# A change to a kernel

A Trainium2 kernel in Tile for eight cores. Each change is traced through the code before it is run; then its result is given, and at the end why.

## The inputs

From the reference program:

~~~python
kernel_name = 'mk_adj_preln_d2_adj_r2_d45499'
_drawn_inputs = setup_float32
def setup_float32(seed: int=0):
    np.random.seed(seed)
    _w = jnp.asarray
    def _rec_inputs():
        import jax
        import jax.numpy as jnp
        _gk = jax.random.key(0)
        x = -8.776e-05 + 1 * jax.random.normal(jax.random.fold_in(_gk, 1), (10000, 128), jnp.float32)
        _a = jax.random.bernoulli(jax.random.fold_in(_gk, 2), 0.0016, (10000, 10000))
        _a = jnp.logical_or(_a, jnp.eye(10000, dtype=bool))
        _af = _a.astype(jnp.float32)
        _af = _af * jax.random.uniform(jax.random.fold_in(_gk, 3), (10000, 10000), jnp.float32, 0.05, 1)
        adj = _af
        return (x, adj)
    x, adj = _rec_inputs()
    def _L0_gnn_setup():
        import jax, jax.numpy as jnp
        import numpy as np
        N_USER = 10000
        N_ITEM = 10000
        HID = 128
        key = jax.random.key(0)
        k1, k2, k3, k4, k5, k6, k7 = jax.random.split(key, 7)
        scale = 1.0 / np.sqrt(HID)
        return {'user_feat': jax.random.normal(k1, (N_USER, HID), dtype=jnp.float32), 'item_feat': jax.random.normal(k2, (N_ITEM, HID), dtype=jnp.float32), 'adj': jax.random.uniform(k3, (N_USER, N_ITEM), dtype=jnp.float32), 'W_item': jax.random.uniform(k4, (HID, HID), dtype=jnp.float32, minval=-scale, maxval=scale), 'b_item': jax.random.uniform(k5, (HID,), dtype=jnp.float32, minval=-scale, maxval=scale), 'W_user': jax.random.uniform(k6, (HID, HID), dtype=jnp.float32, minval=-scale, maxval=scale), 'b_user': jax.random.uniform(k7, (HID,), dtype=jnp.float32, minval=-scale, maxval=scale)}
    _L0_gnn_all = _L0_gnn_setup()
    _L0_gnn_in = {k: v for k, v in _L0_gnn_all.items() if k in ('item_feat', 'W_item', 'b_item', 'W_user', 'b_user')}
    del _L0_gnn_all
    def _L1_gnn_setup():
        import jax, jax.numpy as jnp
        import numpy as np
        key = jax.random.key(0)
        k1, k2, k3, k4 = jax.random.split(key, 4)
        N, F_in, F_out = (4096, 128, 128)
        x = jax.random.normal(k1, (N, F_in), dtype=jnp.float32)
        adj = jax.random.uniform(k2, (N, N), dtype=jnp.float32)
        lim = 1.0 / np.sqrt(F_in)
        W = jax.random.uniform(k3, (F_out, F_in), dtype=jnp.float32, minval=-lim, maxval=lim)
        b = jax.random.uniform(k4, (F_out,), dtype=jnp.float32, minval=-lim, maxval=lim)
        return {'x': x, 'adj': adj, 'W': W, 'b': b}
    _L1_gnn_all = _L1_gnn_setup()
    _L1_gnn_in = {k: v for k, v in _L1_gnn_all.items() if k in ('W', 'b')}
    del _L1_gnn_all
    return {'x': x, 'adj': adj, 'L0_gnn_item_feat': _L0_gnn_in['item_feat'], 'L0_gnn_W_item': _L0_gnn_in['W_item'], 'L0_gnn_b_item': _L0_gnn_in['b_item'], 'L0_gnn_W_user': _L0_gnn_in['W_user'], 'L0_gnn_b_user': _L0_gnn_in['b_user'], 'L1_gnn_W': _L1_gnn_in['W'], 'L1_gnn_b': _L1_gnn_in['b']}
def setup_float32(seed=0):
    import zlib
    import numpy as np
    out = dict(_drawn_inputs(seed))
    spreads = {}
    factors = {}
    for name, (base, spread) in spreads.items():
        noise = np.random.default_rng([zlib.crc32(name.encode()), seed]).standard_normal(out[name].shape)
        drawn = base * np.exp(spread * noise) if base else spread * noise
        out[name] = jnp.asarray(drawn.astype(out[name].dtype))
    for name, factor in factors.items():
        out[name] = (out[name] * factor).astype(out[name].dtype)
    return out
def setup_inputs():
    return {k: jnp.asarray(v).astype(jnp.bfloat16) for k, v in setup_float32(0).items()}
~~~

## The kernel

This version passes the check below.

~~~python
import contextlib
from concourse import mybir
from concourse.kernels.custom_comms.operand import get_peer_info
from concourse.libnrt import PhysicalAddress, logical_to_physical_core_id
from concourse.masks import make_identity
BF16 = mybir.dt.bfloat16
F32 = mybir.dt.float32
U32 = mybir.dt.uint32
ACT = mybir.ActivationFunctionType
ALU = mybir.AluOpType
F = 128
RP = 1250
G = 10
NROW = [128] * 9 + [98]
NK = [8] * 9 + [7]
EPS = 1e-5
GROUPS = [list(range(8))]
BANKS = [[0, 1, 2, 3], [4, 5, 6, 7], [8, 9]]
SEQ = [9, 0, 1, 2, 3, 4, 5, 6, 7, 8]
ORDER = [9, 0, 4, 1, 5, 2, 6, 3, 8, 7]
CHUNKS = [(0, 1), (2, 3), (4,), (5, 6), (7, 8), (9,)]
N_BIG = 23
EARLY = [0, 9, 9, 9, 9, 9, 12, 16, 99, 0]
AHEAD = [0, 4, 4, 4, 4, 4, 0, 0, 10, 0]
FILL = [0] + [1] * 9
MID = [5, 2, 4, 6, 6, 5, 6, 5, 0, 5]
SUMS = 4
LOOPS = 3
FREE = 7
HOLD = [0, 0, 1, 6, 5, 7, 6, 6, 99, 0]
BEFORE = 17
LAG = [1] * 10
SURE = [9] + [1] * 9
N_SMALL = 14
IN_FLIGHT = 5
def input_shard_spec():
    rows = ("core_a", "core_b", "hbm")
    return {"x": (rows, None), "adj": (rows, None)}
def to_rank0(arm):
    chip = arm.logical - arm.logical % 8
    def core(rank):
        return PhysicalAddress.from_phys(logical_to_physical_core_id(chip + rank, arm.node_id_4), node_id=arm.pa.node_id)
    peers = sum(bin(get_peer_info(core(r), core(0)).peer_dma_mask).count("1") for r in range(1, 8))
    return arm.logical % 8, get_peer_info(arm.pa, core(0)), peers
def kernel(tc, ins, outs):
    nc = tc.nc
    x, adj, item = ins["x"], ins["adj"], ins["L0_gnn_item_feat"]
    ov = outs[0].rearrange("(r n) f -> r n f", r=8)
    mine = [nc.dram_tensor(f"mine{g}", [16, NK[g] * F], BF16) for g in range(G)]
    land = [nc.dram_tensor(f"land{g}", [7, n, F], BF16) for g, n in enumerate(NROW)]
    with (
        tc.sbuf_pool(name="const", bufs=1) as cp,
        tc.sbuf_pool(name="adjb", bufs=N_BIG) as apb,
        tc.sbuf_pool(name="adjs", bufs=N_SMALL) as aps,
        tc.sbuf_pool(name="stage", bufs=3) as sp,
        tc.sbuf_pool(name="work", bufs=2) as wp,
        tc.psum_pool(name="acc0", bufs=2) as pa0,
        tc.psum_pool(name="acc1", bufs=1) as pa1,
        tc.psum_pool(name="psm", bufs=1) as psm,
    ):
        sup = cp.tile([128, 79, F], BF16, name="sup")
        itm = cp.tile([128, 79, F + 2], BF16, name="itm")
        with contextlib.ExitStack() as es:
            es.enter_context(tc.manual_schedule())
            flight = []
            def load(g, h):
                t = sp.tile([128, 4, 2, 640], BF16, name="stg")
                lo, w = 640 * h, 640 - 30 * h
                base = 128 * g
                n = NROW[g]
                full = n // 32
                if n < 128:
                    nc.vector.memset(t[:, 3, :, :].bitcast(U32), 0)
                av = adj[base:base + 32 * full, :].rearrange("(b r) (q s c) -> q r b s c", b=full, q=4, s=2)
                for q in range(4):
                    for z in range(2):
                        d = nc.sync.dma_start(out=t[32 * q:32 * q + 32, 0:full, z, 0:w], in_=av[q][:, :, z, lo:lo + w])
                        flight.append(d.ins)
                        if g != SEQ[0] and len(flight) > IN_FLIGHT:
                            tc.add_manual_dep(
                                d.ins, flight[-1 - IN_FLIGHT].name,
                                mybir.DependencyInfo(mybir.DependencyClass.Sync, mybir.DependencyReason.DATA),
                                reason="loads in flight")
                if n < 128:
                    few = t[:, 3, :, :].rearrange("(q r) s w -> r q s w", q=4)
                    aw = adj[base + 96:base + n, :].rearrange("r (q s c) -> r q s c", q=4, s=2)
                    for r in range(n - 96):
                        nc.gpsimd.dma_start(out=few[r][:, :, 0:w], in_=aw[r][:, :, lo:lo + w])
                return t
            def new_tiles():
                return [(apb if len(c) > 1 else aps).tile([128, 4 * len(c), 128], U32,
                                                          name="adjB" if len(c) > 1 else "adjS") for c in CHUNKS]
            def flip(t, tiles, j, b, n):
                m = 32 * b
                c = CHUNKS[j]
                off = 64 * c[0] - 320 * (j // 3)
                u = t[:, b:b + n, :, :].bitcast(U32)
                if j in (2, 5):
                    w = 4 if j == 2 else 3
                    nc.vector.transpose(
                        tiles[j][:, 0:w, m:m + 32 * n].rearrange("p t (b m) -> p b t m", b=n),
                        u[:, :, :, off:off + 16 * w].rearrange("p b s (c t) -> p b t s c", t=w))
                    if j == 5:
                        nc.vector.transpose(
                            tiles[5][:, 3, :].bitcast(BF16)[:, m:m + 32 * n].rearrange("p (b m) -> p b m", b=n),
                            t[:, b:b + n, :, 594:610])
                else:
                    for i in range(n):
                        nc.vector.transpose(
                            tiles[j][:, :, m + 32 * i:m + 32 * i + 32],
                            u[:, i, :, off:off + 128].rearrange("p s (g c t) -> p g t s c", g=2, c=16, t=4))
            def lhs(tiles, k):
                if k == 78:
                    return tiles[5][:, 3, :].bitcast(BF16)[:, 0:128]
                c, i = k // 8, k % 8
                j = next(j for j, cc_ in enumerate(CHUNKS) if c in cc_)
                b = 4 * (c - CHUNKS[j][0]) + i // 2
                return tiles[j][:, b, :].bitcast(BF16).rearrange("p (m e) -> p m e", e=2)[:, :, i % 2]
            def slots(cols):
                return [k for c in cols for k in range(8 * c, 8 * c + NK[c])]
            adjT = {}
            iv = item.rearrange("(r o) f -> r o f", r=8)
            def load_item(g, eng):
                k = 8 if g < 9 else 6
                eng.dma_start(
                    out=sup[:, 8 * g:8 * g + k, :],
                    in_=iv[:, 128 * g:128 * g + 16 * k, :].rearrange("r (c k) f -> r c (k f)", k=k))
            xt = cp.tile([128, G, F], BF16, name="xt")
            nc.gpsimd.memset(xt[:, 9, :], 0.0)
            xs = cp.tile([128, G, F], F32, name="xs")
            pairs = xs[:, 0:4, :].bitcast(BF16)
            sel = xs[:, 4:6, :].rearrange("p a f -> p (a f)").bitcast(BF16).rearrange(
                "p (h e j i) -> p h e j i", h=2, e=2, i=2)
            nc.vector.memset(xs[:, 4:6, :], 0.0)
            nc.scalar.dma_start(out=pairs, in_=x[0:1024, :].rearrange("(a q e) f -> q a (e f)", q=128, e=2))
            nc.scalar.dma_start(out=xt[:, 8, :], in_=x[1024:1152, :])
            nc.scalar.dma_start(out=xt[0:98, 9, :], in_=x[1152:1250, :])
            st0 = [load(SEQ[0], 0)]
            ident = cp.tile([128, 128], BF16, name="ident")
            make_identity(nc, ident[:])
            ones = cp.tile([128, 128], BF16, name="ones")
            nc.gpsimd.memset(ones[:], 1.0 / 128)
            epst = cp.tile([128, 1], F32, name="epst")
            nc.gpsimd.memset(epst[:], EPS)
            root = cp.tile([128, 1], F32, name="root")
            nc.scalar.activation(root[:], epst[:], ACT.Sqrt, bias=epst[:])
            wld, bias, rows = {}, {}, {}
            def load_w(wn, spare):
                wld[wn] = wp.tile([128, 128], BF16, name=spare)
                nc.gpsimd.dma_start(out=wld[wn][:], in_=ins[wn][:, :])
            def load_b(bn, spare):
                t = wp.tile([128, F], BF16, name=spare)
                nc.gpsimd.dma_start(out=t[0:1, :], in_=ins[bn].rearrange("(o f) -> o f", o=1)[:, :])
                rows[bn] = t
            for wn, spare in (("L0_gnn_W_user", "ag"), ("L0_gnn_W_item", "agT"), ("L1_gnn_W", "dg")):
                load_w(wn, spare)
            for bn, spare in (("L0_gnn_b_user", "hr"), ("L0_gnn_b_item", "sd"), ("L1_gnn_b", "hT")):
                load_b(bn, spare)
            for g in range(5):
                load_item(g, nc.sync)
            st0.append(load(SEQ[0], 1))
            for g in range(5, G):
                load_item(g, nc.sync)
            nc.sync.dma_start(out=sup[:, 78, :], in_=iv[:, 1234:1250, :])
            zero = cp.tile([128, 512], BF16, name="zero")
            nc.gpsimd.memset(zero[:], 0.0)
            nc.gpsimd.dma_start(out=mine[9][0:14, 6 * F:7 * F], in_=zero[0:14, 0:F])
            def transposed(src, dst):
                pt = psm.tile([128, 128], BF16, name="ptr")
                nc.tensor.transpose(pt[:], src, ident[:])
                nc.scalar.copy(dst, pt[:])
            for e in range(2):
                nc.vector.tensor_copy(sel[:, :, e, :, e], ident[:].rearrange("p (h j) -> p h j", h=2))
            for i in range(2):
                px = psm.tile([128, 4, F], F32, name="ps")
                for j in range(4):
                    a, h = divmod(4 * i + j, 2)
                    for e in range(2):
                        nc.tensor.matmul(px[:, j, :], sel[:, h, e, :, :].rearrange("p j i -> p (j i)"),
                                         pairs[:, a, e * F:(e + 1) * F], start=(e == 0), stop=(e == 1))
                nc.scalar.copy(xt[:, 4 * i:4 * i + 4, :], px[:])
            wT = {}
            for wn in wld:
                wT[wn] = cp.tile([128, 128], BF16, name=f"T{wn}")
                transposed(wld[wn][:], wT[wn][:])
            acc1 = [pa1.tile([128, len(b), F], F32, name=f"accb{i}") for i, b in enumerate(BANKS)]
            slot = {g: (acc1[i], j) for i, b in enumerate(BANKS) for j, g in enumerate(b)}
            for i, b in enumerate(BANKS):
                nc.tensor.matmul(acc1[i][:].rearrange("p j f -> p (j f)"), zero[:, 0:128], zero[:, 0:128 * len(b)],
                                 start=True, stop=True, skip_group_check=True)
            nc.vector.memset(itm[:, 0:78, F:F + 2], 1.0)
            tiles = new_tiles()
            adjT[SEQ[0]] = tiles
            def copy_item(g, copy=nc.vector.tensor_copy):
                k = 8 if g < 9 else 6
                copy(itm[:, 8 * g:8 * g + k, 0:F], sup[:, 8 * g:8 * g + k, :])
            mv0 = cp.tile([128, G, 2], F32, name="mv0")
            rs0 = cp.tile([128, G], F32, name="rs0")
            nm0 = cp.tile([128, G], F32, name="nm0")
            def stats(lo, hi):
                for g in range(lo, hi):
                    st = wp.tile([128, 6], F32, name="bst")
                    nc.vector.bn_stats(st[:], xt[:, g, :])
                    nc.vector.bn_aggr(mv0[:, g, :], st[:])
            def roots(lo, hi):
                nc.scalar.activation(rs0[:, lo:hi], mv0[:, lo:hi, 1], ACT.Sqrt, bias=epst[:])
            def scales(lo, hi):
                nc.vector.reciprocal(rs0[:, lo:hi], rs0[:, lo:hi])
                nc.vector.scalar_tensor_tensor(nm0[:, lo:hi], mv0[:, lo:hi, 0], -1.0, rs0[:, lo:hi],
                                               ALU.mult, ALU.mult)
            first = ((8, G), (0, 4))
            for lo, hi in first:
                stats(lo, hi)
                roots(lo, hi)
            pb = psm.tile([128, 4, F], F32, name="ps")
            for i, bn in enumerate(rows):
                bias[bn] = cp.tile([128, F], BF16, name=f"B{bn}")
                nc.tensor.matmul(pb[:, i, :], ones[0:1, :], rows[bn][0:1, :], start=True, stop=True)
                nc.scalar.activation(bias[bn][:], pb[:, i, :], ACT.Copy, scale=128.0)
            def flips(g, halves):
                return [(flip, (halves[j // 3], adjT[g], j, b, 4 if j in (2, 5) else 1))
                        for j in range(6) for b in ((0,) if j in (2, 5) else range(4))]
            fl = flips(SEQ[0], st0)
            def take(seq, n):
                for _ in range(min(n, len(seq))):
                    f, a = seq.pop(0)
                    f(*a)
            valid = cp.tile([128, 1], F32, name="valid")
            nc.vector.tensor_reduce(valid[:], ident[:].rearrange("p (a b) -> p a b", b=16)[:, :, 14:16],
                                    mybir.AxisListType.XY, ALU.add)
            nc.vector.tensor_copy(itm[:, 78, F:F + 1], valid[:])
            take(fl, 4)
            for lo, hi in first:
                scales(lo, hi)
            copy_item(0)
            take(fl, 4)
            copy_item(1)
            take(fl, 1)
            for g in range(2, 5):
                copy_item(g)
            take(fl, 9)
            copy_item(8)
            copy_item(9)
            nc.vector.tensor_scalar(itm[:, 78, 0:F], sup[:, 78, :], valid[:], None, ALU.mult)
            def layer0_mm(g, acc, cols):
                for k in slots(cols):
                    nc.tensor.matmul(acc[:], lhs(adjT[g], k), itm[:, k, 0:F + 1], start=(k == 0), stop=(k == 78))
            done = set()
            def layer1(r, c):
                bank, j = slot[r]
                done.add((r, c))
                for k in slots([c]):
                    if r == 9:
                        nc.tensor.matmul(bank[:, j, 0:98], sup[:, k, :], lhs(adjT[r], k)[:, 0:98],
                                         start=False, stop=(k == 78), skip_group_check=True)
                    else:
                        nc.tensor.matmul(bank[:, j, :], lhs(adjT[r], k), sup[:, k, :],
                                         start=False, stop=(k == 78), skip_group_check=True)
            dis = cp.tile([128, G], F32, name="dis")
            def warm(n):
                for _ in range(n):
                    nc.tensor.matmul(acc1[1][:].rearrange("p j f -> p (j f)"), zero[:, 0:128], zero[:, :],
                                     start=False, stop=False, skip_group_check=True)
            user = cp.tile([128, G, F], BF16, name="user")
            def user_act(lo, hi):
                for g in range(lo, hi):
                    nc.scalar.activation(user[:, g, :], xt[:, g, :], ACT.Relu, bias=nm0[:, g:g + 1], scale=rs0[:, g:g + 1])
            def user_t(lo, hi):
                pt = psm.tile([128, 4, 128], BF16, name="ptr")
                for i in range(hi - lo):
                    nc.tensor.transpose(pt[:, i, :], user[:, lo + i, :], ident[:])
                t = wp.tile([128, 4, 128], BF16, name="hTu", bufs=1)
                nc.scalar.copy(t[:, 0:hi - lo, :], pt[:, 0:hi - lo, :])
                return t
            def user_mm(t, lo, hi):
                pu = psm.tile([128, 4, F], F32, name="py")
                for i in range(hi - lo):
                    nc.tensor.matmul(pu[:, i, :], ones[:], bias["L0_gnn_b_user"][:], start=True, stop=False)
                    nc.tensor.matmul(pu[:, i, :], t[:, i, :], wT["L0_gnn_W_user"][:], start=False, stop=True)
                nc.scalar.copy(user[:, lo:hi, :], pu[:, 0:hi - lo, :])
            user_act(8, G)
            warm(6)
            ut = user_t(8, G)
            user_act(0, 4)
            for g in range(5, 8):
                copy_item(g, nc.scalar.copy)
            acc = pa0.tile([128, F + 1], F32, name="acc")
            layer0_mm(SEQ[0], acc, range(5))
            user_mm(ut, 8, G)
            layer0_mm(SEQ[0], acc, range(5, G))
            def self_loop(step, g, sd):
                if step < LOOPS:
                    bank, j = slot[g]
                    if g == 9:
                        nc.tensor.matmul(bank[:, j, 0:98], sd[:], ident[:, 0:98],
                                         start=False, stop=False, skip_group_check=True)
                    else:
                        nc.tensor.matmul(bank[:, j, :], ident[:], sd[:], start=False, stop=False, skip_group_check=True)
                    return
                nc.vector.scalar_tensor_tensor(xs[:, g, :], sd[:], dis[:, g:g + 1], xs[:, g, :], ALU.mult, ALU.add)
            pend = []
            def scratch():
                t = wp.tile([128, 4, 128], BF16, name="hTu", bufs=1)
                return t[:, :, :].rearrange("p a b -> p (a b)")[:, 0:2 * F].bitcast(F32)
            exchange = contextlib.ExitStack()
            cc = exchange.enter_context(tc.collective(replica_groups=GROUPS, shared_outs=[sup[:]], sems=G))
            last = None
            for step, g in enumerate(SEQ):
                fl = []
                if step > 0:
                    acc = nxt
                if step + 1 < G:
                    nxt = pa0.tile([128, F + 1], F32, name="acc")
                if step + 1 < G:
                    after = SEQ[step + 1]
                    s0, s1 = last or (load(after, 0), load(after, 1))
                    adjT[after] = new_tiles()
                    fl = flips(after, (s0, s1))
                todo = [(layer1, (r, c)) for c in SEQ for r in SEQ
                        if (r, c) not in done and max(SEQ.index(r), SEQ.index(c) + LAG[step]) <= step]
                if step == 9:
                    todo = sorted(todo, key=lambda p: (p[1][1] == SEQ[8], ORDER.index(p[1][0])))[0:BEFORE]
                sure = [p for p in todo if SEQ.index(p[1][1]) + SURE[step] <= step]
                todo = [p for p in todo if p not in sure]
                ag = wp.tile([128, F], BF16, name="ag")
                nc.scalar.copy(ag[:], acc[:, 0:F])
                rsum = wp.tile([128, 1], F32, name="rsum")
                nc.scalar.copy(rsum[:], acc[:, F:F + 1])
                if step < SUMS:
                    dg = wp.tile([128, 128], BF16, name="dg")
                    nc.scalar.activation(dg[:], ident[:], ACT.Copy, scale=rsum[:])
                if step == 7:
                    last = (load(SEQ[9], 0), load(SEQ[9], 1))
                take(sure, FILL[step])
                agT = wp.tile([128, 128], BF16, name="agT")
                transposed(ag[:], agT[:])
                take(sure, FILL[step] if step != 2 else 0)
                py = psm.tile([128, F], F32, name="py")
                nc.tensor.matmul(py[:], agT[:], wT["L0_gnn_W_item"][:], start=True, stop=(step >= SUMS))
                if step < SUMS:
                    nc.tensor.matmul(py[:], dg[:], bias["L0_gnn_b_item"][:], start=False, stop=False)
                    nc.tensor.matmul(py[:], ident[:], user[:, g, :], start=False, stop=True)
                take(sure, FILL[step] if not 2 <= step <= 4 else 0)
                take(fl, EARLY[step])
                take(pend, 1)
                if step == 0:
                    stats(4, 8)
                x1 = xs[:, g, :]
                if step < SUMS:
                    nc.vector.scalar_tensor_tensor(x1, py[:], 0.0, xt[:, g, :], ALU.max, ALU.add)
                else:
                    sides = scratch()
                    nc.vector.scalar_tensor_tensor(sides, bias["L0_gnn_b_item"][:], rsum[:], user[:, g, :],
                                                   ALU.mult, ALU.add)
                    nc.vector.tensor_tensor(sides, sides, py[:], ALU.add)
                    nc.vector.scalar_tensor_tensor(x1, sides, 0.0, xt[:, g, :], ALU.max, ALU.add)
                isz = wp.tile([128, 1], F32, name="isz")
                nc.vector.tensor_scalar(isz[:], rsum[:], -1.0, None, ALU.is_equal)
                st = wp.tile([128, 6], F32, name="bst")
                nc.vector.bn_stats(st[:], x1)
                sq = wp.tile([128, 2], F32, name="sq")
                nc.vector.scalar_tensor_tensor(sq[:, 0:1], rsum[:], 1.0, isz[:], ALU.add, ALU.add)
                mv = wp.tile([128, 2], F32, name="bmv")
                nc.vector.bn_aggr(mv[:], st[:])
                nc.vector.tensor_scalar(sq[:, 1:2], mv[:, 1:2], EPS, None, ALU.add)
                rt = wp.tile([128, 2], F32, name="rt")
                nc.scalar.activation(rt[:], sq[:], ACT.Sqrt)
                take(fl, 1)
                ri = wp.tile([128, 2], F32, name="ri")
                nc.vector.reciprocal(ri[:], rt[:])
                nm = wp.tile([128, 1], F32, name="nm")
                nc.vector.scalar_tensor_tensor(nm[:], mv[:, 0:1], -1.0, ri[:, 1:2], ALU.mult, ALU.mult)
                nc.vector.scalar_tensor_tensor(dis[:, g:g + 1], isz[:], 0.0, ri[:, 0:1], ALU.is_equal, ALU.mult)
                if step >= FREE:
                    db = scratch()
                    nc.vector.tensor_scalar(db, bias["L1_gnn_b"][:], dis[:, g:g + 1], None, ALU.mult)
                hr = wp.tile([128, F], BF16, name="hr")
                nc.scalar.activation(hr[:], x1, ACT.Relu, bias=nm[:], scale=ri[:, 1:2])
                if step == 0:
                    roots(4, 8)
                    scales(4, 8)
                if step > 4:
                    take(sure, min(MID[step], len(sure) - 1))
                if step == 0:
                    ut = user_t(0, 4)
                    warm(6)
                if step + 1 < G:
                    layer0_mm(after, nxt, range(AHEAD[step]))
                if step <= 4:
                    take(sure, min(MID[step], len(sure) - 1))
                hT = wp.tile([128, 128], BF16, name="hT")
                transposed(hr[:], hT[:])
                ahead = AHEAD[step]
                if step == 1:
                    layer0_mm(after, nxt, [ahead])
                    ahead += 1
                else:
                    take(sure, FILL[step])
                ps = psm.tile([128, F], F32, name="ps")
                if step < FREE:
                    nc.tensor.matmul(ps[:], ones[:], bias["L1_gnn_b"][:], start=True, stop=False)
                nc.tensor.matmul(ps[:], hT[:], wT["L1_gnn_W"][:], start=(step >= FREE), stop=True)
                sd = wp.tile([128, F], BF16, name="sd")
                if step >= FREE:
                    nc.vector.scalar_tensor_tensor(sd[:], ps[:], dis[:, g:g + 1], db, ALU.mult, ALU.add)
                else:
                    nc.scalar.activation(sd[:], ps[:], ACT.Copy, scale=dis[:, g:g + 1])
                if g < 9:
                    nc.gpsimd.dma_start(out=mine[g][:, :].rearrange("c (k f) -> (c k) f", k=8), in_=sd[:])
                else:
                    nc.gpsimd.dma_start(out=mine[g][:, 0:6 * F].rearrange("c (k f) -> c k f", k=6), in_=sd[0:96, :])
                    nc.gpsimd.dma_start(out=mine[g][14:16, 6 * F:7 * F], in_=sd[96:98, :])
                dst = sup[:, 8 * g:8 * g + NK[g], :].rearrange("p k f -> p (k f)")
                inc = cc.remote_dma_broadcast_einops(dst, mine[g][:, :], remote_sem=cc.sems[g],
                                                     repeat="R c f -> S (R c) f")
                cc.wait_inc(cc.sems[g], inc, acquire=[dst])
                if step == 0:
                    user_act(4, 8)
                take(fl, 99)
                pend = [(self_loop, (step, g, sd))]
                todo = sure + todo
                n = max(0, len(todo) - HOLD[step])
                rest = [[c for c in cols if c >= ahead] for cols in CHUNKS]
                rest = [cols for cols in rest if cols] if step + 1 < G else []
                for i, cols in enumerate(rest):
                    take(todo, n * (i + 1) // len(rest) - n * i // len(rest))
                    layer0_mm(after, nxt, cols)
                    if step == 0 and i == 0:
                        user_mm(ut, 0, 4)
                    if step == 0 and i == 1:
                        ut = user_t(4, 8)
                    if step == 0 and i == 3:
                        user_mm(ut, 4, 8)
                if not rest:
                    take(todo, n)
            take(pend, 1)
            exchange.close()
            co = es.enter_context(tc.collective(replica_groups=GROUPS, shared_outs=[t[:, :, :] for t in land],
                                                sems=G, stream="out"))
            def finish(r, rows):
                n = NROW[r]
                nc.vector.scalar_tensor_tensor(xt[0:n, r, :], rows, dis[0:n, r:r + 1], xs[0:n, r, :], ALU.mult, ALU.add)
                ship(r, n)
            def finish_turned(r, t):
                pt = psm.tile([128, 128], BF16, name="ptr")
                nc.tensor.transpose(pt[0:98, :], t[:, 0:98], ident[:])
                finish(r, pt[0:98, :])
            def ship(r, n):
                nc.scalar.dma_start(out=ov[0, 128 * r:128 * r + n, :], in_=xt[0:n, r, :])
                for arm in tc.SwitchCoreId([mybir.EngineType.Pool, mybir.EngineType.SP]):
                    rank, to, peers = to_rank0(arm)
                    if rank == 0:
                        if r == ORDER[0]:
                            co.wait_entry_barrier(synchronizes=[])
                        co.wait_inc(co.sems[r], peers, acquire=[land[r][:, :, :]])
                        nc.sync.dma_start(out=ov[1:8, 128 * r:128 * r + n, :], in_=land[r][:, :, :])
                    else:
                        co.remote_dma(land[r][rank - 1, :, :], xt[0:n, r, :], remote_sem=co.sems[r], pid=to.peer_pid,
                                      routing_id=to.peer_routing_id, dma_engine_mask=to.peer_dma_mask)
            late = None
            for r in ORDER:
                bank, j = slot[r]
                for c in range(G):
                    if (r, c) not in done:
                        layer1(r, c)
                        if late:
                            finish_turned(*late)
                            late = None
                if r == 9:
                    t = wp.tile([128, 128], BF16, name="agT")
                    nc.scalar.copy(t[:, 0:98], bank[:, j, 0:98])
                    late = (r, t)
                else:
                    finish(r, bank[0:NROW[r], j, :])
~~~

## The check

Each version is built for the chip and then run in the instruction-level simulator with its race detector on. The run must end, and the outputs must be finite and agree with the reference within bounds. A version can fail by a data race, a semaphore race, a deadlock, NaN or inf, wrong values, a read of memory that it has not written, or a refusal by the build. The simulator fills memory that was never written with NaN and refuses most reads of bytes that still belong to an earlier tile. Tile gives a tile its slot at its first write; tiles of one tag take their slots in the order in which the code first writes them, while other ready work may be reordered; a deadlock over slots is found when the kernel is built. The race detector takes semaphore waits and drains, with what follows from them, as order. Queue order serves between TensorE's matmuls and transposes, except in the row-tile case below; on another engine it does not order a compute instruction's write after an earlier compute instruction's read, whatever the distance. It also counts as data races, when nothing orders them, two engines on one PSUM bank and 32-partition quadrant, reads included; two matmuls from different row tiles of one tiling mode into one bank and quadrant; and two Pool instructions in which different Q7 cores both read or both write the same 16 partitions, the cores being counted from each operand's start partition. A wait on an engine's compute instruction covers its earlier compute instructions. Most reads of SBUF or PSUM bytes last written under another tensor's name are refused, padding included.

## Change 1, to the kernel above

~~~diff
--- before.py
+++ after.py
@@ -238,7 +238,9 @@
             take(fl, 1)
             for g in range(2, 5):
                 copy_item(g)
+            stats(4, 8)
             take(fl, 9)
+            scales(4, 8)
             copy_item(8)
             copy_item(9)
             nc.vector.tensor_scalar(itm[:, 78, 0:F], sup[:, 78, :], valid[:], None, ALU.mult)
@@ -282,6 +284,7 @@
             warm(6)
             ut = user_t(8, G)
             user_act(0, 4)
+            roots(4, 8)
             for g in range(5, 8):
                 copy_item(g, nc.scalar.copy)
             acc = pa0.tile([128, F + 1], F32, name="acc")
@@ -343,8 +346,10 @@
                 take(sure, FILL[step] if not 2 <= step <= 4 else 0)
                 take(fl, EARLY[step])
                 take(pend, 1)
-                if step == 0:
-                    stats(4, 8)
+                isz = wp.tile([128, 1], F32, name="isz")
+                nc.vector.tensor_scalar(isz[:], rsum[:], -1.0, None, ALU.is_equal)
+                sq = wp.tile([128, 2], F32, name="sq")
+                nc.vector.scalar_tensor_tensor(sq[:, 0:1], rsum[:], 1.0, isz[:], ALU.add, ALU.add)
                 x1 = xs[:, g, :]
                 if step < SUMS:
                     nc.vector.scalar_tensor_tensor(x1, py[:], 0.0, xt[:, g, :], ALU.max, ALU.add)
@@ -354,12 +359,8 @@
                                                    ALU.mult, ALU.add)
                     nc.vector.tensor_tensor(sides, sides, py[:], ALU.add)
                     nc.vector.scalar_tensor_tensor(x1, sides, 0.0, xt[:, g, :], ALU.max, ALU.add)
-                isz = wp.tile([128, 1], F32, name="isz")
-                nc.vector.tensor_scalar(isz[:], rsum[:], -1.0, None, ALU.is_equal)
                 st = wp.tile([128, 6], F32, name="bst")
                 nc.vector.bn_stats(st[:], x1)
-                sq = wp.tile([128, 2], F32, name="sq")
-                nc.vector.scalar_tensor_tensor(sq[:, 0:1], rsum[:], 1.0, isz[:], ALU.add, ALU.add)
                 mv = wp.tile([128, 2], F32, name="bmv")
                 nc.vector.bn_aggr(mv[:], st[:])
                 nc.vector.tensor_scalar(sq[:, 1:2], mv[:, 1:2], EPS, None, ALU.add)
@@ -376,9 +377,6 @@
                     nc.vector.tensor_scalar(db, bias["L1_gnn_b"][:], dis[:, g:g + 1], None, ALU.mult)
                 hr = wp.tile([128, F], BF16, name="hr")
                 nc.scalar.activation(hr[:], x1, ACT.Relu, bias=nm[:], scale=ri[:, 1:2])
-                if step == 0:
-                    roots(4, 8)
-                    scales(4, 8)
                 if step > 4:
                     take(sure, min(MID[step], len(sure) - 1))
                 if step == 0:
~~~

### Trace

1. The hunks in order.
 - Setup, after `copy_item(4)`: adds `stats(4, 8)` (VectorE; reads `xt[:, 4:8]`, writes tag `bst` and `mv0[:, 4:8, :]`), then after nine flips `scales(4, 8)` (VectorE; `rs0[:, 4:8]` in place, `nm0[:, 4:8]`).
 - After `user_act(0, 4)`: adds `roots(4, 8)` (ScalarE; `mv0` to `rs0[:, 4:8]`).
 - Step loop: removes `stats(4, 8)` at step 0 and moves `isz` and `sq[:, 0:1]` ahead of `x1`.
 - The old places of `isz` and `sq` are removed.
 - After `hr`: removes `roots(4, 8)` and `scales(4, 8)`.
 No semaphore, PSUM bank or DMA is touched.

2. Does the moved `stats(4, 8)` find its input? It reads `xt[:, g, :]` for g = 4..7. These columns come from `nc.scalar.copy(xt[:, 4 * i:4 * i + 4, :], px[:])` at i = 1, traced well before. The read is a tracked RAW dependency from ScalarE to VectorE, so Tile orders it after the copy. `bn_aggr` writes `mv0[:, g, :]` for the same g. Groups 8, 9 and 0..3 are done by `first`, so the four calls complete 0..9. This input is closed by the px copies.

3. Tag `bst` has two slots in `wp`. The setup now allocates ten `bst` tiles rather than six before the loop. Each is written by `bn_stats` and last read by the next `bn_aggr`, so every slot frees at once in VectorE code order. No cycle arises.

4. Moved `isz` and `sq`. `isz` reads `rsum`, written by `nc.scalar.copy(rsum[:], acc[:, F:F + 1])` earlier in the same step. `sq[:, 0:1]` reads `rsum` and `isz`, both written by then. `sq[:, 1:2]` is still written after `bn_aggr(mv)`, and `rt` reads both columns after that. At step 0, a middle step and step 9 the order is the same: `rsum`, `isz`, `sq` 0, `x1`, `mv`, `sq` 1, `rt`. Two slots per tag; the previous step's readers (`rt`, `dis`) do not depend on the next step's tiles. All operands are SBUF fp32 of 128 partitions, legal on VectorE. These moves only change timing.

5. Now the order of the triple. The original order was `stats`, `roots`, `scales`, as in `first`, where the loop with `roots(lo, hi)` precedes the loop with `scales(lo, hi)`. In the new text, `scales(4, 8)` stands right after `take(fl, 9)`, ahead of `copy_item(8)`. `roots(4, 8)` stands much later, after `ut = user_t(8, G)` and `user_act(0, 4)`. Does anything write `rs0[:, 4:8]` before the first of them?

6. Writers of `rs0`: `roots(8, 10)` writes columns 8, 9; `roots(0, 4)` writes columns 0..3; `scales` on the same ranges rewrites those. Columns 4..7 have no writer before `scales(4, 8)`. Its first instruction is `nc.vector.reciprocal(rs0[:, lo:hi], rs0[:, lo:hi])`, which reads these four columns. Could dependency tracking make it wait for the later `roots`? Dependencies follow the code order: the later activation is a write after this read and write, so it waits for the reciprocal, never the reverse. `manual_schedule()` encloses the section, and no line reverses the two.

7. Might the bytes hold something else? `rs0` is its own name in `const`, `bufs=1`, so no earlier tile under its tag occupied the slot. The four columns are memory never written, which the simulator fills with NaN. So the reciprocal reads unwritten memory on every schedule and on every core, and gives NaN.

8. Consequence if the run goes on: the next instruction computes `nm0[:, 4:8]` from `mv0` mean, -1 and the NaN reciprocal, so `nm0` is NaN too. `roots(4, 8)` then overwrites `rs0[:, 4:8]` with a finite standard deviation, never inverted. At step 0 `user_act(4, 8)` uses NaN `bias` and a wrong `scale`, feeding `user[:, 4:8, :]`, through which groups 4..7 would be spoiled.

9. Remaining places: removing the step-0 `roots` and `scales` leaves `user_act(4, 8)` with producers that exist, in the wrong order. No race appears, since every access is tracked within one tile between ScalarE and VectorE.

10. Ranking. The read of never-written `rs0[:, 4:8]` by the early reciprocal is certain and comes during setup, before the loop. The NaN in `nm0` and the uninverted scale follow from it. The forecast is a failure by a read of unwritten memory, with NaN as its visible form.

Verdict before the run: it reads memory that it has not written, or goes out of bounds (chance of passing: 2 in 100).

### Result

The version read memory that it had not written, or went out of bounds.

~~~text
concourse.bass_interp.WorkerFailure: Worker process crashed during simulation: 1 (exit code 1), 2 (exit code 1), 3 (exit code 1), 4 (exit code 1), 5 (exit code 1), 6 (exit code 1), 7 (exit code 1), 8 (exit code 1)
Worker 1 raised RuntimeError: Attempt to read data for sbuf tensor rs0_238 (id: 33) accessed memory that's uninitialized
(The other workers' errors are in this exception's `raised`, and on stderr.)
~~~

## Trying a fix

Steps 5 to 7 found this fault: `rs0_238` is `rs0`, whose columns 4 to 7 the reciprocal of `scales(4, 8)` reads unwritten. A repair must put `scales(4, 8)` after `roots(4, 8)`; lowering it keeps all three calls in setup and ScalarE's order as changed.

~~~diff
--- before.py
+++ after.py
@@ -241,5 +241,4 @@
             stats(4, 8)
             take(fl, 9)
-            scales(4, 8)
             copy_item(8)
             copy_item(9)
@@ -286,4 +285,5 @@
             user_act(0, 4)
             roots(4, 8)
+            scales(4, 8)
             for g in range(5, 8):
                 copy_item(g, nc.scalar.copy)
~~~

The reciprocal now reads columns that `roots(4, 8)` has written, and `user_act(4, 8)` at step 0 still comes later. VectorE gains a wait on ScalarE, but the ScalarE work up to that activation needs only VectorE results queued earlier, so no cycle forms. No tile or space is added. The moved `isz` and `sq` writes follow `rsum` and keep two slots each. A different timing exposing a race is the small risk left. Chance of passing: 93 in 100.

The patched version was refused by the build.

~~~text
(StreamTranspose: I-273)Source Kernel "test_kernel:timed_kernel"File "kernel.py",line 109 [INTERNAL_ERROR] [NCC_IXCG824] StreamTranspose src pattern num_elem must be 1 - Please open a support ticket at https:/issues/new. You may also be able to obtain more information using the 'XLA_IR_DEBUG' and 'XLA_HLO_DEBUG' environment variables.
~~~

### A second try, on top of the first

The read of `rs0_238` is no longer the reported fault; the build now refuses a `StreamTranspose` at line 109, which counts to `nc.vector.transpose(` in the last branch of `flip`. Its source order `p g t s c` has four free dimensions, 2, 4, 2 and 16, while the output merges to 8 by 32. The message wants a source `num_elem` of 1, likely that of the fourth dimension. No moved line touches `flip`, and the message does not tell why the starting kernel passed with it, so the trigger stays open. A repair can supply sources of at most three free dimensions: one transpose per `g`. The `p b t s c` form for chunks 2 and 5 has four as well, and is split by `b`.

~~~diff
--- before.py
+++ after.py
@@ -98,7 +98,8 @@
                 if j in (2, 5):
                     w = 4 if j == 2 else 3
-                    nc.vector.transpose(
-                        tiles[j][:, 0:w, m:m + 32 * n].rearrange("p t (b m) -> p b t m", b=n),
-                        u[:, :, :, off:off + 16 * w].rearrange("p b s (c t) -> p b t s c", t=w))
+                    for i in range(n):
+                        nc.vector.transpose(
+                            tiles[j][:, 0:w, m + 32 * i:m + 32 * i + 32],
+                            u[:, i, :, off:off + 16 * w].rearrange("p s (c t) -> p t s c", t=w))
                     if j == 5:
                         nc.vector.transpose(
@@ -107,7 +108,8 @@
                 else:
                     for i in range(n):
-                        nc.vector.transpose(
-                            tiles[j][:, :, m + 32 * i:m + 32 * i + 32],
-                            u[:, i, :, off:off + 128].rearrange("p s (g c t) -> p g t s c", g=2, c=16, t=4))
+                        for h in range(2):
+                            nc.vector.transpose(
+                                tiles[j][:, 4 * h:4 * h + 4, m + 32 * i:m + 32 * i + 32],
+                                u[:, i, :, off + 64 * h:off + 64 * h + 64].rearrange("p s (c t) -> p t s c", t=4))
             def lhs(tiles, k):
                 if k == 78:
~~~

Each split transpose has source dimensions 4 or 3, 2 and 16, and writes the same words: index `64 * h + 4 * c + t` still lands in row `4 * h + t`. Tiles, slots and the count of `flip` calls stay; only VectorE instructions increase. The main risk is that the refused `num_elem` is not the fourth one, or that the trigger lies in something not printed, which would leave the refusal in place. Chance of passing: 50 in 100.

The patched version passed the check.

The pass confirms that `scales(4, 8)` after `roots(4, 8)` cures the unwritten read. It also shows the build accepting the split transposes (the patched version was not run on a chip). It does not show why the four-dimension form was refused here and accepted in the starting kernel, nor which dimension was meant. Neither branch's split in `flip` was tested alone. One transpose becomes two, or four for chunks 2 and 5.

## Why change 1 failed

Dependencies are tracked from the traced accesses, so a `roots` traced after the reciprocal waits for it and cannot supply it. Before change 1, `roots(4, 8)` stood directly ahead of `scales(4, 8)` at step 0, which protected these lines.

A chip would be harmed by the early reciprocal too (not run). `nm0[:, 4:8]` would come from leftover bytes, and `roots` would then leave `rs0[:, 4:8]` as an uninverted deviation, which `user_act(4, 8)` uses as `scale`.

The trace in hindsight. The forecast for change 1 was right, by the real cause. Steps 5 to 7 decided it: the order of `roots` and `scales`, the writers of `rs0` by column, and the tile's own slot.

What did not hold is "and gives NaN" in step 7 and "with NaN as its visible form" in step 10: no NaN appeared, because the simulator raised an error at the read itself. Step 8's effect on groups 4 to 7 was not reached for the same reason.

The patched version keeps the early `stats(4, 8)` and the moved `isz` and `sq`. The trace did not foresee the refusal of a transpose; none of its steps looks at `flip`, which change 1 leaves alone.

To carry over. When a chain of helpers that update one tile in place is split and moved, list for each column range who writes it before the first read in the new code order; Tile keeps the traced order of dependent accesses and will not restore the intended one.
